# Attention message pass: head weights and the index row moved into PSUM, two-deep accumulation banks, new order of the vector engine's work

A Trainium2 kernel in raw Bass, reviewed for correctness before it was run.

## The reference

~~~python
import numpy as np
import jax
import jax.numpy as jnp
def _softmax(x, axis=-1):
    return jax.nn.softmax(x, axis=axis)
def _gelu(x):
    return jax.nn.gelu(x, approximate=True)
def _silu(x):
    return jax.nn.silu(x)
def _sigmoid(x):
    return jax.nn.sigmoid(x)
def _layernorm(x, axis=-1, eps=1e-05):
    m = jnp.mean(x, axis=axis, keepdims=True)
    v = jnp.var(x, axis=axis, keepdims=True)
    return (x - m) / jnp.sqrt(v + eps)
def _scatter_add(tgt, idx, src, axis=0):
    return tgt.at[idx].add(src)
def _segment_sum(src, seg, n):
    return jax.ops.segment_sum(src, seg, n)
kernel_name = 'mk_gnn_resnorm_d4_gnn_r8_bb08ed'
def setup_inputs(seed: int=0):
    np.random.seed(seed)
    _w = jnp.asarray
    def _rec_inputs():
        import jax
        import jax.numpy as jnp
        _gk = jax.random.key(seed)
        x = -8.776e-05 + 1 * jax.random.normal(jax.random.fold_in(_gk, 1), (1250, 512), jnp.float32)
        src = jax.random.randint(jax.random.fold_in(_gk, 2), (20000,), 0, 1250, jnp.int32)
        dst = jax.random.randint(jax.random.fold_in(_gk, 3), (20000,), 0, 1250, jnp.int32)
        _o = jnp.argsort(dst, stable=True)
        src = src[_o]
        dst = dst[_o]
        edge_type_2 = jax.random.randint(jax.random.fold_in(_gk, 15), (20000,), 0, 2, jnp.int32)
        edge_type_8 = jax.random.randint(jax.random.fold_in(_gk, 16), (20000,), 0, 8, jnp.int32)
        edge_weight = jax.random.uniform(jax.random.fold_in(_gk, 17), (20000,), jnp.float32, 0.0, 0.999999)
        return (x, src, dst, edge_type_2, edge_type_8, edge_weight)
    x, src, dst, edge_type_2, edge_type_8, edge_weight = _rec_inputs()
    def _L0_gnn_setup():
        import jax, jax.numpy as jnp
        import numpy as np
        N_NODES = 1250
        N_EDGES = 20000
        D_FEAT = 512
        OUT_CH = 512
        key = jax.random.key(seed)
        k1, k2, k3, k4 = jax.random.split(key, 4)
        x = jax.random.normal(k1, (N_NODES, D_FEAT), dtype=jnp.float32)
        edge_index = jax.random.randint(k2, (N_EDGES, 2), 0, N_NODES, dtype=jnp.int64)
        W = jax.random.normal(k3, (OUT_CH, 2 * D_FEAT), dtype=jnp.float32) / np.sqrt(2 * D_FEAT)
        b = jax.random.normal(k4, (OUT_CH,), dtype=jnp.float32) * 0.01
        return {'x': x, 'edge_index': edge_index, 'num_local_nodes': N_NODES, 'W': W, 'b': b}
    _L0_gnn_all = _L0_gnn_setup()
    _L0_gnn_in = {k: v for k, v in _L0_gnn_all.items() if k in ('W', 'b')}
    del _L0_gnn_all
    def _L1_gnn_setup():
        import jax, jax.numpy as jnp
        import numpy as np
        N, IN_DIM, H, D, E = (6250, 512, 8, 64, 100000)
        NEG_SLOPE = 0.2
        LN_EPS = 1e-05
        key = jax.random.key(seed)
        ks = jax.random.split(key, 8)
        x = jax.random.normal(ks[0], (N, IN_DIM), dtype=jnp.float32)
        edge_index = jax.random.randint(ks[1], (2, E), 0, N, dtype=jnp.int64)
        edge_type = jax.random.randint(ks[2], (E,), 0, 8, dtype=jnp.int64)
        edge_weight = jax.random.uniform(ks[3], (E,), dtype=jnp.float32)
        W = jax.random.normal(ks[4], (H * D, IN_DIM), dtype=jnp.float32) * (1.0 / np.sqrt(IN_DIM))
        a_src = jax.random.normal(ks[5], (H, D), dtype=jnp.float32) * (1.0 / np.sqrt(D))
        a_dst = jax.random.normal(ks[6], (H, D), dtype=jnp.float32) * (1.0 / np.sqrt(D))
        et_emb = jax.random.normal(ks[7], (8, H), dtype=jnp.float32)
        ln_gamma = jnp.ones((H * D,), dtype=jnp.float32)
        ln_beta = jnp.zeros((H * D,), dtype=jnp.float32)
        return {'x': x, 'edge_index': edge_index, 'edge_type': edge_type, 'edge_weight': edge_weight, 'W': W, 'a_src': a_src, 'a_dst': a_dst, 'et_emb': et_emb, 'ln_gamma': ln_gamma, 'ln_beta': ln_beta}
    _L1_gnn_all = _L1_gnn_setup()
    _L1_gnn_in = {k: v for k, v in _L1_gnn_all.items() if k in ('W', 'a_src', 'a_dst', 'et_emb', 'ln_gamma', 'ln_beta')}
    del _L1_gnn_all
    def _L2_gnn_setup():
        import jax, jax.numpy as jnp
        import numpy as np
        N_NODES = 1250
        N_EDGES = 20000
        IN_DIM = 512
        OUT_DIM = 512
        LN_EPS = 1e-05
        key = jax.random.key(seed)
        k_x, k_src, k_ws, k_wn = jax.random.split(key, 4)
        x = jax.random.normal(k_x, (N_NODES, IN_DIM), dtype=jnp.float32)
        edge_src = jax.random.randint(k_src, (N_EDGES,), 0, N_NODES, dtype=jnp.int32)
        edge_dst = jnp.repeat(jnp.arange(N_NODES, dtype=jnp.int32), N_EDGES // N_NODES)
        deg = jnp.full((N_NODES,), float(N_EDGES // N_NODES), dtype=jnp.float32)
        scale = 1.0 / np.sqrt(IN_DIM)
        W_self = jax.random.normal(k_ws, (OUT_DIM, IN_DIM), dtype=jnp.float32) * scale
        W_neigh = jax.random.normal(k_wn, (OUT_DIM, IN_DIM), dtype=jnp.float32) * scale
        bias = jnp.zeros((OUT_DIM,), dtype=jnp.float32)
        gamma = jnp.ones((OUT_DIM,), dtype=jnp.float32)
        beta = jnp.zeros((OUT_DIM,), dtype=jnp.float32)
        return {'x': x, 'edge_src': edge_src, 'edge_dst': edge_dst, 'deg': deg, 'W_self': W_self, 'W_neigh': W_neigh, 'bias': bias, 'gamma': gamma, 'beta': beta}
    _L2_gnn_all = _L2_gnn_setup()
    _L2_gnn_in = {k: v for k, v in _L2_gnn_all.items() if k in ('W_self', 'W_neigh', 'bias', 'gamma', 'beta')}
    del _L2_gnn_all
    def _L3_gnn_setup():
        import jax, jax.numpy as jnp
        import numpy as np
        NUM_RELATIONS = 2
        NUM_BASES = 30
        HIDDEN = 512
        N_NODES = 1250
        N_EDGES = 20000
        def rgcn_gate_layer(x, row, col, edge_type, basis, att, gate_w, root, bias):
            H = x.shape[1]
            w = jnp.einsum('rb,bio->rio', att, basis)
            x_j = x[col]
            msgs = []
            for r in range(NUM_RELATIONS):
                gate = jax.nn.sigmoid(x_j @ gate_w[r, :, 0])
                msgs.append(gate[:, None] * x_j @ w[r])
            msg = jnp.where((edge_type == 0)[:, None], msgs[0], msgs[1])
            agg = jax.ops.segment_sum(msg, row, num_segments=x.shape[0])
            return agg + x @ root + bias
        key = jax.random.key(seed)
        ks = jax.random.split(key, 16)
        H, R, B = (HIDDEN, NUM_RELATIONS, NUM_BASES)
        bound = 1.0 / np.sqrt(B * H)
        u = lambda k, shape: jax.random.uniform(k, shape, jnp.float32, -bound, bound)
        inp = {'x': jax.random.normal(ks[0], (N_NODES, H), jnp.float32), 'edge_index': jax.random.randint(ks[1], (2, N_EDGES), 0, N_NODES, jnp.int32), 'edge_type': jax.random.randint(ks[2], (N_EDGES,), 0, R, jnp.int32), 'basis1': u(ks[3], (B, H, H)), 'att1': u(ks[4], (R, B)), 'gate_w1': u(ks[5], (R, H, 1)), 'root1': u(ks[6], (H, H)), 'bias1': u(ks[7], (H,)), 'basis2': u(ks[8], (B, H, H)), 'att2': u(ks[9], (R, B)), 'gate_w2': u(ks[10], (R, H, 1)), 'root2': u(ks[11], (H, H)), 'bias2': u(ks[12], (H,))}
        return inp
    _L3_gnn_all = _L3_gnn_setup()
    _L3_gnn_in = {k: v for k, v in _L3_gnn_all.items() if k in ('basis1', 'att1', 'gate_w1', 'root1', 'bias1', 'basis2', 'att2', 'gate_w2', 'root2', 'bias2')}
    del _L3_gnn_all
    return {'x': x, 'src': src, 'dst': dst, 'edge_type_2': edge_type_2, 'edge_type_8': edge_type_8, 'edge_weight': edge_weight, 'L0_gnn_W': _L0_gnn_in['W'], 'L0_gnn_b': _L0_gnn_in['b'], 'L1_gnn_W': _L1_gnn_in['W'], 'L1_gnn_a_src': _L1_gnn_in['a_src'], 'L1_gnn_a_dst': _L1_gnn_in['a_dst'], 'L1_gnn_et_emb': _L1_gnn_in['et_emb'], 'L1_gnn_ln_gamma': _L1_gnn_in['ln_gamma'], 'L1_gnn_ln_beta': _L1_gnn_in['ln_beta'], 'L2_gnn_W_self': _L2_gnn_in['W_self'], 'L2_gnn_W_neigh': _L2_gnn_in['W_neigh'], 'L2_gnn_bias': _L2_gnn_in['bias'], 'L2_gnn_gamma': _L2_gnn_in['gamma'], 'L2_gnn_beta': _L2_gnn_in['beta'], 'L3_gnn_basis1': _L3_gnn_in['basis1'], 'L3_gnn_att1': _L3_gnn_in['att1'], 'L3_gnn_gate_w1': _L3_gnn_in['gate_w1'], 'L3_gnn_root1': _L3_gnn_in['root1'], 'L3_gnn_bias1': _L3_gnn_in['bias1'], 'L3_gnn_basis2': _L3_gnn_in['basis2'], 'L3_gnn_att2': _L3_gnn_in['att2'], 'L3_gnn_gate_w2': _L3_gnn_in['gate_w2'], 'L3_gnn_root2': _L3_gnn_in['root2'], 'L3_gnn_bias2': _L3_gnn_in['bias2']}
def reference(x, src, dst, edge_type_2, edge_type_8, edge_weight, L0_gnn_W, L0_gnn_b, L1_gnn_W, L1_gnn_a_src, L1_gnn_a_dst, L1_gnn_et_emb, L1_gnn_ln_gamma, L1_gnn_ln_beta, L2_gnn_W_self, L2_gnn_W_neigh, L2_gnn_bias, L2_gnn_gamma, L2_gnn_beta, L3_gnn_basis1, L3_gnn_att1, L3_gnn_gate_w1, L3_gnn_root1, L3_gnn_bias1, L3_gnn_basis2, L3_gnn_att2, L3_gnn_gate_w2, L3_gnn_root2, L3_gnn_bias2):
    import jax
    import jax.numpy as jnp
    def _L0_gnn_ref(x, edge_index, num_local_nodes, W, b):
        import jax, jax.numpy as jnp
        import numpy as np
        N_NODES = 1250
        N_EDGES = 20000
        D_FEAT = 512
        OUT_CH = 512
        src = edge_index[:, 0]
        tgt = edge_index[:, 1]
        x_i = x[src]
        x_j = x[tgt]
        x_ij = jnp.concatenate([x_i, x_j], axis=1)
        m_ij = jax.nn.relu(x_ij @ W.T + b)
        out = jax.ops.segment_sum(m_ij, src, num_segments=num_local_nodes)
        return out
    def _L1_gnn_ref(x, edge_index, edge_type, edge_weight, W, a_src, a_dst, et_emb, ln_gamma, ln_beta):
        import jax, jax.numpy as jnp
        import numpy as np
        N, IN_DIM, H, D, E = (6250, 512, 8, 64, 100000)
        NEG_SLOPE = 0.2
        LN_EPS = 1e-05
        n, h_, d_ = (x.shape[0], a_src.shape[0], a_src.shape[1])
        h = (x @ W.T).reshape(n, h_, d_)
        src, dst = (edge_index[0], edge_index[1])
        h_src = h[src]
        e_src = jnp.einsum('ehd,hd->eh', h_src, a_src)
        e_dst = jnp.einsum('ehd,hd->eh', h[dst], a_dst)
        e = jax.nn.leaky_relu(e_src + e_dst, NEG_SLOPE)
        e = e * (1.0 + et_emb[edge_type])
        e = e * edge_weight[:, None]
        e_max = jnp.zeros((n, h_), x.dtype).at[dst].max(e)
        e = jnp.exp(e - e_max[dst])
        e_sum = jnp.zeros((n, h_), x.dtype).at[dst].add(e)
        alpha = e / (e_sum[dst] + 1e-10)
        msg = h_src * alpha[:, :, None]
        out = jnp.zeros((n, h_, d_), x.dtype).at[dst].add(msg).reshape(n, h_ * d_)
        out = out + x
        mu = jnp.mean(out, axis=-1, keepdims=True)
        var = jnp.var(out, axis=-1, keepdims=True)
        return (out - mu) / jnp.sqrt(var + LN_EPS) * ln_gamma + ln_beta
    def _L2_gnn_ref(x, edge_src, edge_dst, deg, W_self, W_neigh, bias, gamma, beta):
        import jax, jax.numpy as jnp
        import numpy as np
        N_NODES = 1250
        N_EDGES = 20000
        IN_DIM = 512
        OUT_DIM = 512
        LN_EPS = 1e-05
        n = x.shape[0]
        h_self = jnp.einsum('nd,od->no', x, W_self)
        neigh_sum = jax.ops.segment_sum(x[edge_src], edge_dst, num_segments=n)
        neigh_mean = neigh_sum / jnp.maximum(deg, 1.0)[:, None]
        h_neigh = jnp.einsum('nd,od->no', neigh_mean, W_neigh)
        h = h_self + h_neigh + bias
        mu = jnp.mean(h, axis=-1, keepdims=True)
        var = jnp.mean(jnp.square(h - mu), axis=-1, keepdims=True)
        h = (h - mu) * jax.lax.rsqrt(var + LN_EPS)
        return h * gamma + beta
    def _L3_gnn_ref(x, edge_index, edge_type, basis1, att1, gate_w1, root1, bias1, basis2, att2, gate_w2, root2, bias2):
        import jax, jax.numpy as jnp
        import numpy as np
        NUM_RELATIONS = 2
        NUM_BASES = 30
        HIDDEN = 512
        N_NODES = 1250
        N_EDGES = 20000
        def rgcn_gate_layer(x, row, col, edge_type, basis, att, gate_w, root, bias):
            H = x.shape[1]
            w = jnp.einsum('rb,bio->rio', att, basis)
            x_j = x[col]
            msgs = []
            for r in range(NUM_RELATIONS):
                gate = jax.nn.sigmoid(x_j @ gate_w[r, :, 0])
                msgs.append(gate[:, None] * x_j @ w[r])
            msg = jnp.where((edge_type == 0)[:, None], msgs[0], msgs[1])
            agg = jax.ops.segment_sum(msg, row, num_segments=x.shape[0])
            return agg + x @ root + bias
        row, col = (edge_index[0], edge_index[1])
        h = jax.nn.relu(rgcn_gate_layer(x, row, col, edge_type, basis1, att1, gate_w1, root1, bias1))
        out = rgcn_gate_layer(h, row, col, edge_type, basis2, att2, gate_w2, root2, bias2)
        return out
    edge_index = jnp.stack([src, dst])
    edge_index_t = jnp.stack([src, dst], axis=1)
    deg = jnp.maximum(jax.ops.segment_sum(jnp.ones(dst.shape, jnp.float32), dst, num_segments=1250), 1.0)
    x = _layernorm(x + _L0_gnn_ref(x, edge_index_t, 1250, L0_gnn_W, L0_gnn_b), axis=-1)
    x = _layernorm(x + _L1_gnn_ref(x, edge_index, edge_type_8, edge_weight, L1_gnn_W, L1_gnn_a_src, L1_gnn_a_dst, L1_gnn_et_emb, L1_gnn_ln_gamma, L1_gnn_ln_beta), axis=-1)
    x = _layernorm(x + _L2_gnn_ref(x, src, dst, deg, L2_gnn_W_self, L2_gnn_W_neigh, L2_gnn_bias, L2_gnn_gamma, L2_gnn_beta), axis=-1)
    x = _layernorm(x + _L3_gnn_ref(x, edge_index, edge_type_2, L3_gnn_basis1, L3_gnn_att1, L3_gnn_gate_w1, L3_gnn_root1, L3_gnn_bias1, L3_gnn_basis2, L3_gnn_att2, L3_gnn_gate_w2, L3_gnn_root2, L3_gnn_bias2), axis=-1)
    return x
_drawn_inputs = setup_inputs
def setup_inputs(seed=0):
    import zlib
    import numpy as np
    out = dict(_drawn_inputs(seed))
    spreads = {'L1_gnn_ln_gamma': (1.0, 0.2),
     'L1_gnn_ln_beta': (0.0, 0.1),
     'L2_gnn_bias': (0.0, 0.1),
     'L2_gnn_gamma': (1.0, 0.2),
     'L2_gnn_beta': (0.0, 0.1)}
    factors = {'L0_gnn_b': 3.003,
     'L3_gnn_basis1': 8.0,
     'L3_gnn_att1': 8.0,
     'L3_gnn_gate_w1': 8.0,
     'L3_gnn_root1': 8.0,
     'L3_gnn_bias1': 8.0,
     'L3_gnn_basis2': 8.0,
     'L3_gnn_att2': 8.0,
     'L3_gnn_gate_w2': 8.0,
     'L3_gnn_root2': 7.226,
     'L3_gnn_bias2': 8.0}
    for name, (base, spread) in spreads.items():
        noise = np.random.default_rng([zlib.crc32(name.encode()), seed]).standard_normal(out[name].shape)
        drawn = base * np.exp(spread * noise) if base else spread * noise
        out[name] = jnp.asarray(drawn.astype(out[name].dtype))
    for name, factor in factors.items():
        out[name] = (out[name] * factor).astype(out[name].dtype)
    return out
~~~

## The kernel before

This version passed the check below.

Parts that the change does not touch are left out, as marked.

~~~python
import concourse.bass as bass
from concourse import mybir
from contextlib import ExitStack
import numpy as np
F32, BF16, I32 = mybir.dt.float32, mybir.dt.bfloat16, mybir.dt.int32
F32R, F16 = mybir.dt.float32r, mybir.dt.float16
ALU, ACT, AX = mybir.AluOpType, mybir.ActivationFunctionType, mybir.AxisListType
P = 128
N, E, D = 1250, 20000, 512
NB = -(-N // P)
NP = NB * P
EP, T = 125, 160
GT = 16
LB = 4
HI, LO = NP >> LB, 1 << LB
KO = HI + LO
PAIRS = E // 256 + NB
SLOTS = 2 * PAIRS
REL = 2
BUCKETS = REL * NB
SRC_PAIRS = -(-((E + BUCKETS * (P - 1)) // P + NB) // 16) * 8
SRC_SLOTS = 2 * SRC_PAIRS
assert SRC_PAIRS * 2 >= (E + BUCKETS * (P - 1)) // P + NB
H, DH = 8, 64
def stage_semaphores(nc, ctx, name):
# ... lines 26 to 30 left out
    def sem(what):
        taken.append(nc.alloc_semaphore(name=f"{name}_{what}_{nc.next_id()}"))
# ... lines 33 to 41 left out
def wait(eng, sem, value):
    if isinstance(value, int) and value <= 0:
        return
    eng.wait_ge(sem, value)
def peeled(eng, n, body, first=1, last=0):
    for i in range(first):
        body(i)
# ... lines 49 to 52 left out
def is_first(i):
    return isinstance(i, int) and i == 0
def lagged(eng, steps, width, works, last=0):
    most = max(lag for lag, _ in works)
    def step(i):
# ... lines 58 to 68 left out
def constants():
# ... lines 70 to 75 left out
    c["iota_hi"] = np.tile(np.arange(HI), (P, 1))
    c["iota_lo"] = np.tile(np.arange(LO), (P, 1))
    c["iota_p"] = np.tile(np.arange(P), (P, 1))
    c["pair_start"] = np.tile(np.arange(SRC_PAIRS) * 256, (P, 1))
    c["iota_slot"] = np.tile(np.arange(SRC_SLOTS), (P, 1))
# ... lines 81 to 88 left out
    c["block_head"] = on_his(np.tile(((m % hb == 0) & (m > 0))[:, None] * 1.0, (1, P)))
# ... lines 90 to 96 left out
CONSTS, CAT = constants()
# ... lines 98 to 103 left out
BASES = 30
BCH = 4
BW = 4096
class Basis:
    PIECES = D * D // BCH // BW
    STEPS = PIECES // 2
# ... lines 110 to 113 left out
    def begin(self, ctx, sem):
        nc, K = self.nc, BCH * BASES
        sb = lambda n, s, d: ctx.enter_context(nc.sbuf_tensor(f"{self.name}_{n}", s, d))
# ... lines 117 to 119 left out
        self.ps = ctx.enter_context(nc.psum_tensor(f"{self.name}_ps", [P, 4, D], F32))
# ... lines 121 to 140 left out
    def start_multiply(self, pe):
        pe.wait_ge(self.mixed, 16 * BCH * REL)
    def multiply(self, pe, i, k):
        pe.wait_ge(self.loaded[k], (i + 1) * (16 * BCH))
        for s in range(2):
# ... lines 146 to 152 left out
    def store(self, act):
        def step(i):
            for k in range(2):
                wait(act, self.stored[k], i * 64)
                for s in range(2):
                    act.wait_ge(self.used, i * 4 + (k * 2 + s + 1))
                    self.nc.scalar.copy(self.wout[:, k, s, :], self.ps[:, k * 2 + s, :]).then_inc(self.moved, 1)
                act.wait_ge(self.moved, i * 4 + (k * 2 + 2))
                for q in range(4):
# ... lines 162 to 167 left out
def sort_edges(nc, name, C, identb, key, packed, pair_block, block_f, pos_p, pos_s, value):
    with ExitStack() as ctx:
        sb = lambda n, s, d: ctx.enter_context(nc.sbuf_tensor(f"{name}_{n}", s, d))
# ... lines 171 to 186 left out
        with ExitStack() as c1:
            sem = stage_semaphores(nc, c1, name)
            pt = c1.enter_context(nc.psum_tensor(f"{name}_pT", [KO, 2, 8, 128], BF16))
            pc = c1.enter_context(nc.psum_tensor(f"{name}_pC", [HI, GT, LO], F32))
            pe_ = c1.enter_context(nc.psum_tensor(f"{name}_pE", [EP, 4, 4, 128], F32))
# ... lines 192 to 196 left out
            G = T // GT
            @block.vector
            def _(v):
# ... lines 200 to 204 left out
                link(nc.vector.tensor_copy(lof[:, :], ti[:, :]))
                def build(g, _):
                    for f, iota, a, n in ((hif, "iota_hi", 0, HI), (lof, "iota_lo", HI, LO)):
                        nc.vector.tensor_tensor(
                            onehot[:, bass.ds(g * GT, GT), a:a + n],
                            C.f(iota, EP).unsqueeze(1).to_broadcast([EP, GT, n]),
                            f[:, bass.ds(g * GT, GT)].unsqueeze(2).to_broadcast([EP, GT, n]), ALU.is_equal,
                        ).then_inc(onehots_ready, 1)
                def rank(g, _):
                    for u in range(GT):
# ... lines 215 to 217 left out
                        nc.vector.scalar_tensor_tensor(
                            eqtmp[:, u % 4, :], pe_[:, u // 4, u % 4, 0:EP], 2.0,
                            C.f("earlier", EP)[:, 0:EP], ALU.is_equal, ALU.mult,
                            accum_out=rankin[:, bass.ds(g * GT + u, 1)]).then_inc(ranked, 1)
                lagged(v, G, 1, [(0, build), (2, rank)])
            @block.tensor
            def _(pe):
# ... lines 225 to 239 left out
                def compare(g, _):
                    pe.wait_ge(moved, g * 3 + 2)
                    for u in range(GT):
# ... lines 243 to 246 left out
                        if u % 4 == 3:
                            ins.then_inc(compared, 1)
                lagged(pe, G, 1, [(0, turn), (1, compare)])
            @block.scalar
            def _(act):
# ... lines 252 to 259 left out
        with ExitStack() as c1:
            sem = stage_semaphores(nc, c1, name)
            ps = c1.enter_context(nc.psum_tensor(f"{name}_pS", [HI, 4], F32))
            pp = c1.enter_context(nc.psum_tensor(f"{name}_pP", [P, PAIRS], F32))
            pg = c1.enter_context(nc.psum_tensor(f"{name}_pG", [EP, 2, GT, 2, LO], F32))
# ... lines 265 to 270 left out
            def _(v):
# ... lines 272 to 277 left out
                v.wait_ge(summed, 1)
                link(nc.vector.tensor_scalar(smalli[:, 0:1], ps[:, 0:1], 255.0, None, ALU.add))
                link(nc.vector.tensor_scalar(smalli[:, 1:2], smalli[:, 0:1], 8, 8,
                                             ALU.logical_shift_right, ALU.logical_shift_left))
                nc.vector.tensor_copy(small[:, 2:3], smalli[:, 1:2]).then_inc(pads_ready, 1)
                v.wait_ge(summed, 2)
                link(nc.vector.tensor_copy(small[:, 4:6], ps[:, 1:3]))
                link(nc.vector.tensor_tensor(small[:, 3:4], small[:, 4:5], small[:, 5:6], ALU.add))
                nc.vector.tensor_scalar(atleast[:, :], C.f("pair_start", HI)[:, 0:PAIRS], small[:, 5:6], None,
# ... lines 287 to 296 left out
                with v.Fori(0, T // GT // 2) as g:
                    for w in range(2):
                        v.wait_ge(gathered, g * 2 + (w + 1))
                        nc.vector.tensor_tensor(
                            tmp[:, :, :, :], pg[:, w, :, :, :],
                            onehot[:, bass.ds(g * 2 * GT + w * GT, GT), HI:KO].unsqueeze(2).to_broadcast([EP, GT, 2, LO]),
                            ALU.mult).then_inc(taken, 1)
                        v.wait_ge(taken, g * 2 + (w + 1))
# ... lines 305 to 319 left out
            def _(pe):
                pe.wait_ge(tot_ready, 1)
                total = inc[:, LO - 1, T - 1:T]
                nc.tensor.matmul(ps[:, 0:1], C.f("same_block", HI), total, start=True, stop=True
                                 ).then_inc(summed, 1)
                pe.wait_ge(pads_ready, 1)
                nc.tensor.matmul(ps[:, 1:2], C.f("lower_in_block", HI), total, start=True, stop=True)
                nc.tensor.matmul(ps[:, 2:3], C.f("first_of_lower_block", HI), small[:, 2:3],
                                 start=True, stop=True).then_inc(summed, 1)
                pe.wait_ge(pairs_ready, 1)
# ... lines 330 to 343 left out
def bucket_edges(nc, name, C, key, rel, packed, pair_block, tile_bucket, tile_bank, bucket_end, pos_p, pos_s, value):
    with ExitStack() as ctx:
        sb = lambda n, s, d: ctx.enter_context(nc.sbuf_tensor(f"{name}_{n}", s, d))
# ... lines 347 to 364 left out
        pC = ctx.enter_context(nc.psum_tensor(f"{name}_pC", [P, 2, BUCKETS], F32))
# ... lines 366 to 368 left out
        def _(v):
# ... lines 370 to 376 left out
            nc.vector.memset(upto[:, 0:1], 0.0)
            link(nc.vector.tensor_tensor(mine[:, :, :], C.f("iota_p", EP)[:, 0:BUCKETS].unsqueeze(2).to_broadcast([EP, BUCKETS, T]),
                                         bucket[:, :].unsqueeze(1).to_broadcast([EP, BUCKETS, T]), ALU.is_equal))
            link(nc.vector.tensor_tensor_scan(before[:, :, :].rearrange("p b t -> p (b t)"),
                                              mine[:, :, :].rearrange("p b t -> p (b t)"),
# ... lines 382 to 406 left out
            link(nc.vector.tensor_tensor(before[:, :, :], before[:, :, :],
                                         shift[:, :].unsqueeze(2).to_broadcast([EP, BUCKETS, T]), ALU.add))
            link(nc.vector.tensor_tensor(mine[:, :, :], mine[:, :, :], before[:, :, :], ALU.mult))
            link(nc.vector.tensor_reduce(bucket[:, :], mine[:, :, :].rearrange("p b t -> p t b"), AX.X, ALU.add))
# ... lines 411 to 415 left out
            link(nc.vector.tensor_tensor(
                atleast[:, :, :], C.f("pair_start", 1).unsqueeze(1).to_broadcast([1, NB - 1, SRC_PAIRS]),
                start[0:1, 1:NB, 0].unsqueeze(2).to_broadcast([1, NB - 1, SRC_PAIRS]), ALU.is_ge))
            link(nc.vector.tensor_reduce(block_of[:, :], atleast[:, :, :].rearrange("p b j -> p j b"), AX.X, ALU.add))
            nc.vector.tensor_copy(pair_block, block_of[:, :])
# ... lines 421 to 423 left out
            link(nc.vector.tensor_tensor(
                tile_after[:, :, :], C.f("iota_slot", 1).unsqueeze(1).to_broadcast([1, BUCKETS - 1, SRC_SLOTS]),
                first_tile[:, 1:BUCKETS].unsqueeze(2).to_broadcast([1, BUCKETS - 1, SRC_SLOTS]), ALU.is_ge))
            link(nc.vector.tensor_reduce(bucket_of[:, :], tile_after[:, :, :].rearrange("p b j -> p j b"), AX.X, ALU.add))
            link(nc.vector.tensor_copy(tile_bucket, bucket_of[:, :]))
# ... lines 429 to 436 left out
def place_edges(nc, name, C, slots, pos_p, pos_s, value, extra, sorted_out, basis=None):
    values = [0] if extra is None else [0, 1]
    RING, STEP = 4, 8 if basis is None else T // Basis.STEPS
    with ExitStack() as c1:
        sem = stage_semaphores(nc, c1, name)
        onp = c1.enter_context(nc.sbuf_tensor(f"{name}_onehot_p", [EP, RING, P], F32))
        ons = c1.enter_context(nc.sbuf_tensor(f"{name}_onehot_s", [EP, RING, 2, slots], F32))
        po = c1.enter_context(nc.psum_tensor(f"{name}_pO", [P, 2, D], F32))
# ... lines 445 to 456 left out
        def _(v):
            if basis:
                basis.clear_mix()
            def step(i):
                for u in range(STEP):
                    k = u % RING
                    t = i * STEP + u
                    wait(v, placed, i * STEP + (u + 1 - RING))
                    nc.vector.tensor_scalar(onp[:, k, :], C.f("iota_p", EP), pos_p[:, bass.ds(t, 1)], None,
                                            ALU.is_equal)
                    if extra is not None:
                        nc.vector.tensor_scalar(ons[:, k, 1, :], C.f("iota_slot", EP)[:, 0:slots], pos_s[:, bass.ds(t, 1)],
                                                extra[:, bass.ds(t, 1)], ALU.is_equal, ALU.mult)
                    nc.vector.tensor_scalar(ons[:, k, 0, :], C.f("iota_slot", EP)[:, 0:slots], pos_s[:, bass.ds(t, 1)],
                                            value[:, bass.ds(t, 1)], ALU.is_equal, ALU.mult).then_inc(built, 1)
            peeled(v, T // STEP, step)
            v.wait_ge(placed, T)
            for n in values:
                nc.vector.tensor_copy(sorted_out[n], po[:, n, 0:slots])
        @block.tensor
        def _(pe):
            def step(i, first=False, last=False):
                for u in range(STEP):
                    pe.wait_ge(built, i * STEP + (u + 1))
                    for n in values:
                        ins = nc.tensor.matmul(po[:, n, 0:slots], onp[:, u % RING, :], ons[:, u % RING, n, :],
                                               start=first and u == 0, stop=last and u == STEP - 1)
                    ins.then_inc(placed, 1)
                    if basis and u % (STEP // 2) == STEP // 2 - 1:
                        if first and u < STEP // 2:
                            basis.start_multiply(pe)
                        basis.multiply(pe, i, u // (STEP // 2))
            step(0, first=True)
            with pe.Fori(1, T // STEP - 1) as i:
                step(i)
            step(T // STEP - 1, last=True)
def flat(ap):
    return ap.rearrange("p a n -> p (a n)")
BODYP = 8
NSTEP = PAIRS // BODYP
def attention_pass(nc, name, C, table, idx, loc, pair_block, acc, weight, side):
    ns = H + 1
    with ExitStack() as ctx:
        sb = lambda n, s, d: ctx.enter_context(nc.sbuf_tensor(f"{name}_{n}", s, d))
        ps = lambda n, s, d: ctx.enter_context(nc.psum_tensor(f"{name}_{n}", s, d))
        sem = stage_semaphores(nc, ctx, name)
        rows = sb("rows", [P, BODYP, 2, D], F32)
        ohr = sb("onehot_ring", [P, 4, 2, P], F32)
        pS, pN = ps("pS", [P, 4, D], F32), ps("pN", [P, 4, D], F32)
        got = [sem(f"got{q}") for q in range(BODYP)]
        zeroed, built, weighted = sem("zeroed"), sem("onehot_built"), sem("weighted")
        summed, added, nadded = sem("summed"), sem("added"), sem("nadded")
        block = ctx.enter_context(nc.Block())
        @block.gpsimd
        def _(pool):
            for j in range(PAIRS):
                q = j % BODYP
                wait(pool, summed, j + 1 - BODYP)
                for s in range(2):
                    pool.indirect_dma_start(rows[:, q, s, :], None, table,
                                            bass.IndirectOffsetOnAxis(idx[:, j * 2 + s:j * 2 + s + 1], 0)).then_inc(got[q], 16)
        @block.vector
        def _(v):
            nc.vector.memset(acc[:, :, :], 0.0).then_inc(zeroed, 1)
            nc.vector.memset(side[:, :, :], 0.0).then_inc(zeroed, 1)
            v.wait_ge(zeroed, 2)
            def build(i, u):
                wait(v, summed, i * BODYP + (u - 3))
                nc.vector.tensor_tensor(
                    ohr[:, u % 4, :, :], C.f("iota_p").unsqueeze(1).to_broadcast([P, 2, P]),
                    loc[:, bass.ds(i * 16 + u * 2, 2)].unsqueeze(2).to_broadcast([P, 2, P]),
                    ALU.is_equal).then_inc(built, 1)
            def multiply(i, u):
                v.wait_ge(got[u], (i + 1) * 32)
                r = rows[:, u, :, :].rearrange("p s (h d) -> p s h d", h=H)
                nc.vector.tensor_tensor(
                    r, r, weight[:, bass.ds(i * 16 + u * 2, 2), 0:H].unsqueeze(3).to_broadcast([P, 2, H, DH]),
                    ALU.mult).then_inc(weighted, 1)
            def accumulate(i, u):
                j = i * BODYP + u
                b = v.value_load(pair_block[0:1, bass.ds(j, 1)], min_val=0, max_val=NB - 1)
                v.wait_ge(summed, j + 1)
                wait(v, added, j)
                a = flat(acc[:, bass.ds(b, 1), :])
                nc.vector.tensor_tensor(a, pS[:, u % 4, :], a, ALU.add).then_inc(added, 1)
                wait(v, nadded, j)
                a = flat(side[:, bass.ds(b, 1), :])
                nc.vector.tensor_tensor(a, pN[:, u % 4, 0:ns], a, ALU.add).then_inc(nadded, 1)
            lagged(v, NSTEP, BODYP, [(0, build), (0, multiply), (2, accumulate)], last=1)
        @block.tensor
        def _(pe):
            def scatter(i, u):
                j = i * BODYP + u
                pe.wait_ge(built, j + 1)
                pe.wait_ge(weighted, j + 1)
                wait(pe, nadded, j - 3)
                wait(pe, added, j - 3)
                for s in range(2):
                    nc.tensor.matmul(pS[:, u % 4, :], ohr[:, u % 4, s, :], rows[:, u, s, :],
                                     start=s == 0, stop=s == 1)
                    ins = nc.tensor.matmul(
                        pN[:, u % 4, 0:ns], ohr[:, u % 4, s, :],
                        weight[:, bass.ds(i * 16 + (u * 2 + s), 1), :].rearrange("p a h -> p (a h)"),
                        start=s == 0, stop=s == 1)
                ins.then_inc(summed, 1)
            lagged(pe, NSTEP, BODYP, [(0, scatter)], last=1)
CH = ((0, 512), (512, 1024), (1024, NP))
def count_edges(nc, name, C, loc, dst, tile_bucket, tile_bank, bucket_end, counts):
    RING, U = 4, 8
    with ExitStack() as ctx:
        sb = lambda n, s, d: ctx.enter_context(nc.sbuf_tensor(f"{name}_{n}", s, d))
        sem = stage_semaphores(nc, ctx, name)
        iota = sb("iota", [P, NP], F16)
        iota_lo = sb("iota_lo", [P, P], F16)
        zero = sb("zero", [P, D], F32)
        ohs, ohd = sb("onehot_s", [P, RING, P], F16), sb("onehot_d", [P, RING, NP], F16)
        pA = ctx.enter_context(nc.psum_tensor(f"{name}_pA", [P, 2, 3 * D], F32))
        iota_ready, zeroed, built, done, taken, emptied = (
            sem("iota_ready"), sem("zeroed"), sem("built"), sem("done"), sem("taken"), sem("emptied"))
        block = ctx.enter_context(nc.Block())
        @block.vector
        def _(v):
            nc.vector.memset(zero[:, :], 0.0).then_inc(zeroed, 1)
            nc.vector.tensor_copy(iota_lo[:, :], C.f("iota_p"))
            for c in range(NB):
                ins = nc.vector.tensor_scalar(iota[:, c * P:(c + 1) * P], C.f("iota_p"), float(c * P), None, ALU.add)
            ins.then_inc(iota_ready, 1)
            v.wait_ge(iota_ready, 1)
            def build(i, u):
                t = i * U + u
                wait(v, done, t + 2 - RING)
                nc.vector.tensor_scalar(ohs[:, u % RING, :], iota_lo[:, :], loc[:, bass.ds(t, 1)], None, ALU.is_equal)
                nc.vector.tensor_scalar(ohd[:, u % RING, :], iota[:, :], dst[:, bass.ds(t, 1)], None, ALU.is_equal
                                        ).then_inc(built, 1)
            lagged(v, SRC_SLOTS // U, U, [(0, build)])
        @block.tensor
        def _(pe):
            pe.sem_inc(done, 1)
            def step(i):
                group = bass.ds(i * U, U)
                _, turn = nc.values_load_multi_w_load_instructions(
                    tile_bucket[0:1, group], (mybir.EngineType.PE,), min_val=1, max_val=BUCKETS,
                    skip_runtime_bounds_check_because="a sum of as many comparisons")
                _, bank = nc.values_load_multi_w_load_instructions(
# ... lines 601 to 628 left out
def store_counts(nc, name, ident, counts, both, by_target):
    with ExitStack() as ctx:
        sb = lambda n, s, d: ctx.enter_context(nc.sbuf_tensor(f"{name}_{n}", s, d))
# ... lines 632 to 634 left out
        pT = ctx.enter_context(nc.psum_tensor(f"{name}_pT", [P, 2, 3, D], F32))
        added, laid, moved, moved_last = sem("added"), sem("laid"), sem("moved"), sem("moved_last")
        stored = [sem(f"stored{k}") for k in range(2)]
        block = ctx.enter_context(nc.Block())
# ... lines 639 to 657 left out
        def _(v):
            for k in range(BUCKETS):
                b, r = k // REL, k % REL
                if r == 0:
                    wait(v, stored[b % 2], b // 2 * 32)
                    nc.vector.tensor_tensor(total[:, b % 2, :], counts[:, b, 0, :], counts[:, b, 1, :], ALU.add
                                            ).then_inc(added, 1)
                v.wait_ge(laid, k + 1)
                nc.vector.tensor_copy(turned[:, b % 2, r, 2 * D:NP], pT[:, k % 2, 2, 0:NP - 2 * D]).then_inc(moved_last, 1)
        @block.sync
        def _(sp):
            for b in range(NB):
                rows = slice(b * P, (b + 1) * P)
                sp.wait_ge(added, b + 1)
                sp.dma_start(both[rows, :], total[:, b % 2, :].bitcast(F32)).then_inc(stored[b % 2], 16)
                sp.wait_ge(moved, (b + 1) * REL)
                sp.wait_ge(moved_last, (b + 1) * REL)
                sp.dma_start(by_target[rows, :], turned[:, b % 2, :, :].rearrange("p r n -> p (r n)").bitcast(F32)
                             ).then_inc(stored[b % 2], 16)
            for k in range(2):
                sp.wait_ge(stored[k], NB // 2 * 32)
def edge_convolution(nc, name, C, identb, p_parts, q_table, idx, loc, pair_block, acc):
    RING, FR = BODYP, mybir.dt.float32r
    with ExitStack() as ctx:
        sb = lambda n, s, d: ctx.enter_context(nc.sbuf_tensor(f"{name}_{n}", s, d))
        ps = lambda n, s, d: ctx.enter_context(nc.psum_tensor(f"{name}_{n}", s, d))
        sem = stage_semaphores(nc, ctx, name)
        rows = sb("rows", [P, RING, 2, D], F32)
        ohb = sb("onehot_bf16", [P, 4, 2, P], BF16)
        ohf = sb("onehot_f32", [P, RING, 2, P], F32)
        ohT = sb("onehotT", [P, 2, 2, P], FR)
        pT = ps("pT", [P, 2, 8, P], BF16)
        pP = ps("pP", [P, 2, 2, D], F32)
        pS = ps("pS", [P, 2, D], F32)
        got = [sem(f"got{q}") for q in range(RING)]
        built, turned, turned_out, widened = (
            sem("onehot_built"), sem("turned"), sem("turned_out"), sem("onehot_widened"))
        looked, summand, relued, summed, added = sem("looked"), sem("summand"), sem("relued"), sem("summed"), sem("added")
        block = ctx.enter_context(nc.Block())
        @block.gpsimd
        def _(pool):
            for j in range(SRC_PAIRS):
                q = j % RING
                wait(pool, summed, j + 1 - RING)
                for s in range(2):
                    pool.indirect_dma_start(rows[:, q, s, :], None, q_table,
                                            bass.IndirectOffsetOnAxis(idx[:, j * 2 + s:j * 2 + s + 1], 0)).then_inc(got[q], 16)
        @block.vector
        def _(v):
            def build(i, u):
                j = i * BODYP + u
                wait(v, turned, j - 3)
                wait(v, widened, j - 3)
                nc.vector.tensor_tensor(
                    ohb[:, u % 4, :, :], C.f("iota_p").unsqueeze(1).to_broadcast([P, 2, P]),
                    loc[:, bass.ds(i * 16 + u * 2, 2)].unsqueeze(2).to_broadcast([P, 2, P]),
                    ALU.is_equal).then_inc(built, 1)
            def add(i, u):
                v.wait_ge(got[u], (i + 1) * 32)
                v.wait_ge(looked, i * BODYP + (u + 1))
                nc.vector.tensor_tensor(rows[:, u, :, :], rows[:, u, :, :], pP[:, u % 2, :, :],
                                        ALU.add).then_inc(summand, 1)
            def accumulate(i, u):
                j = i * BODYP + u
                b = v.value_load(pair_block[0:1, bass.ds(j, 1)], min_val=0, max_val=NB - 1)
                v.wait_ge(summed, j + 1)
                wait(v, added, j)
                a = flat(acc[:, bass.ds(b, 1), :])
                nc.vector.tensor_tensor(a, pS[:, u % 2, :], a, ALU.add).then_inc(added, 1)
            lagged(v, SRC_PAIRS // BODYP, BODYP, [(0, build), (2, add), (4, accumulate)])
        @block.scalar
        def _(act):
            def evacuate(i, u):
                j = i * BODYP + u
                act.wait_ge(turned, j + 1)
                wait(act, looked, j - 1)
# ... lines 734 to 736 left out
            def relu(i, u):
                act.wait_ge(summand, i * BODYP + (u + 1))
                nc.scalar.activation(rows[:, u, :, :], rows[:, u, :, :], ACT.Relu).then_inc(relued, 1)
            lagged(act, SRC_PAIRS // BODYP, BODYP, [(0, evacuate), (2, relu)])
        @block.tensor
        def _(pe):
            def turn(i, u):
                j = i * BODYP + u
                pe.wait_ge(built, j + 1)
                wait(pe, turned_out, j - 1)
# ... lines 747 to 749 left out
            def look(i, u):
                j = i * BODYP + u
                b = pe.value_load(pair_block[0:1, bass.ds(j, 1)], min_val=0, max_val=NB - 1)
                pe.wait_ge(turned_out, j + 1)
# ... lines 754 to 759 left out
            def scatter(i, u):
                j = i * BODYP + u
                pe.wait_ge(widened, j + 1)
                pe.wait_ge(relued, j + 1)
                wait(pe, added, j - 1)
                for s in range(2):
                    ins = nc.tensor.matmul(pS[:, u % 2, :], ohf[:, u, s, :], rows[:, u, s, :],
                                           start=s == 0, stop=s == 1)
                ins.then_inc(summed, 1)
            lagged(pe, SRC_PAIRS // BODYP, BODYP, [(0, turn), (1, look), (3, scatter)])
UPPER = -1 << 12
class BlockChain:
# ... lines 772 to 775 left out
    def end(self):
        if self.length is None:
            self.length = self.count
        assert self.length == self.count
    def __call__(self, ins):
        self.count += 1
# ... lines 782 to 785 left out
class Normal:
    def __init__(self, nc, ctx, sem, name, per_block):
        sb = lambda n, w: ctx.enter_context(nc.sbuf_tensor(f"{name}_{n}", [P, w], F32))
# ... lines 789 to 806 left out
def node_stage(nc, name, X, ident, prepare, n_stats, weights, save, targets, narrow=None,
               keep_xT=None, ahead=None):
    nw = len(weights)
    with ExitStack() as ctx:
        sb = lambda n, s, d: ctx.enter_context(nc.sbuf_tensor(f"{name}_{n}", s, d))
# ... lines 812 to 818 left out
        pt = ctx.enter_context(nc.psum_tensor(f"{name}_pT", [P, 4, P], F32))
        py = ctx.enter_context(nc.psum_tensor(f"{name}_pY", [P, 2, nw, D], F32))
        pn = ctx.enter_context(nc.psum_tensor(f"{name}_pN", [P, 2, nn], F32)) if narrow else None
# ... lines 822 to 883 left out
        def _(pe):
            def turn(b, k):
# ... lines 886 to 889 left out
                ins.then_inc(transposed, 1)
            def multiply(b, k):
                pe.wait_ge(xcopied, b + 1)
                if n_dve:
# ... lines 894 to 905 left out
            def step(i):
                for k in range(2):
                    turn(i * 2 + k, k)
                    if k or not is_first(i):
                        multiply(i * 2 + (k - 1), 1 - k)
            peeled(pe, NB // 2, step, 2)
            multiply(NB - 1, 1)
        @block.scalar
        def _(act):
# ... lines 915 to 948 left out
        def _(sp):
            with sp.Fori(0, NB // 2) as i:
                for k in range(2):
# ... lines 952 to 956 left out
                    for w in tabled:
                        sp.dma_start(targets[w][bass.ds(rows, P), :], yr[:, k, w, :]).then_inc(stored[k], 16)
            for k in range(2):
                sp.wait_ge(stored[k], NB // 2 * 16 * len(tabled))
class Normal3:
    def __init__(self, nc, ctx, sem, name, n_stats):
        sb = lambda n, w: ctx.enter_context(nc.sbuf_tensor(f"{name}_{n}", [P, NB, n_stats, w], F32))
# ... lines 964 to 989 left out
def project_nodes(nc, name, ident, rows, split, own, gate_w=None, norm=None, ahead=None):
    nw = len(split) + 1
    with ExitStack() as ctx:
        sb = lambda n, s, d: ctx.enter_context(nc.sbuf_tensor(f"{name}_{n}", s, d))
# ... lines 994 to 996 left out
        pt = ctx.enter_context(nc.psum_tensor(f"{name}_pT", [P, 4, P], F32))
        py = ctx.enter_context(nc.psum_tensor(f"{name}_pY", [P, 2, nw, D], F32))
        pn = ctx.enter_context(nc.psum_tensor(f"{name}_pN", [P, 2, REL], F32)) if gate_w is not None else None
# ... lines 1000 to 1035 left out
        def _(pe):
            def turn(b):
# ... lines 1038 to 1042 left out
                ins.then_inc(turned, 1)
            def multiply(b):
                k = b % 2
                pe.wait_ge(copied, b + 1)
# ... lines 1047 to 1087 left out
def aggregate(nc, name, relations, count_rows, parts, finish, n_stats, fetch=(), aside=None, result=None):
    K = relations * NB
    with ExitStack() as ctx:
        sb = lambda n, s, d: ctx.enter_context(nc.sbuf_tensor(f"{name}_{n}", s, d))
        sem = stage_semaphores(nc, ctx, name)
        number = sb("number", [P, 2, K, P], F32R)
        pA = ctx.enter_context(nc.psum_tensor(f"{name}_pA", [P, 4, D], F32))
# ... lines 1095 to 1152 left out
class TurnWeights:
    def __init__(self, nc, name, ident, pairs):
        self.nc, self.name, self.ident, self.pairs = nc, name, ident, pairs
    def begin(self, ctx, sem):
        nc = self.nc
        self.raw = ctx.enter_context(nc.sbuf_tensor(f"{self.name}_raw", [P, 2, 4, D], F32))
        self.pt = ctx.enter_context(nc.psum_tensor(f"{self.name}_pT", [P, 2, 4, P], F32))
# ... lines 1160 to 1182 left out
GS = 4
# ... lines 1184 to 1189 left out
def edge_scores(nc, name, C, identb, est, edt, src_lo, src_block, loc, pair_block, es_out, ed_out,
                emb, types, weight, factor):
    U = 4
    STEPS = SLOTS // GS // U
    with ExitStack() as ctx:
        sb = lambda n, s, d: ctx.enter_context(nc.sbuf_tensor(f"{name}_{n}", s, d))
        ps = lambda n, s, d: ctx.enter_context(nc.psum_tensor(f"{name}_{n}", s, d))
# ... lines 1197 to 1209 left out
        ES, ED = GS * NB * H, GS * H
# ... lines 1211 to 1233 left out
        def _(v):
# ... lines 1235 to 1237 left out
            v.sem_inc(tables, 1)
            def build(i, u):
                wait(v, turned, i * U + (u - 1))
                s = bass.ds((i * U + u) * GS, GS)
# ... lines 1242 to 1251 left out
            def mask(i, u):
# ... lines 1253 to 1258 left out
                nc.vector.tensor_tensor(
                    mine[:, u % 2, :, :, :],
                    pl[:, u % 2, 0:ES].rearrange("p (s b h) -> p s h b", h=H, b=NB),
                    ohb[:, u, :, :].unsqueeze(2).to_broadcast([P, GS, H, NB]), ALU.mult).then_inc(masked, 1)
            def take(i, u):
                g = i * U + u
# ... lines 1265 to 1325 left out
EC = H + 1
L = SLOTS // PAIRS * P
def attention_weights(nc, name, C, es, ed, factor, loc, block_f, wt, turner):
    with ExitStack() as ctx:
        sb = lambda n, s, d: ctx.enter_context(nc.sbuf_tensor(f"{name}_{n}", s, d))
# ... lines 1331 to 1344 left out
        pT = ctx.enter_context(nc.psum_tensor(f"{name}_pT", [P, 5, D], F32))
        pt_small = ctx.enter_context(nc.psum_tensor(f"{name}_pSmall", [P, D], F32))
# ... lines 1347 to 1468 left out
def gnn(nc, ins, consts, out):
    dram = lambda n, s: nc.dram_tensor(n, s, F32, kind="Internal").ap()
# ... lines 1471 to 1474 left out
    VECS = ["L0_gnn_b", "L1_gnn_ln_gamma", "L1_gnn_ln_beta", "L2_gnn_bias", "L2_gnn_gamma", "L2_gnn_beta",
            "L3_gnn_bias1", "L3_gnn_bias2"]
    with ExitStack() as top:
        keep = lambda n, s, d: top.enter_context(nc.sbuf_tensor(n, s, d))
        C = Const(keep("const_table", [P, CONSTS.shape[1]], F32))
# ... lines 1480 to 1490 left out
        with ExitStack() as ctx:
            sb = lambda n, s, d: ctx.enter_context(nc.sbuf_tensor(n, s, d))
# ... lines 1493 to 1526 left out
            with ExitStack() as c1:
                counts = c1.enter_context(nc.sbuf_tensor("counts", [P, NB, REL, NP], F32))
                dst = c1.enter_context(nc.sbuf_tensor("dst_of_src", [P, SRC_SLOTS], F32))
                with ExitStack() as c2:
                    itmp = c2.enter_context(nc.sbuf_tensor("unpack_src", [P, 2, SRC_SLOTS], I32))
# ... lines 1532 to 1542 left out
        V = {n: vec[:, k, :] for k, n in enumerate(VECS)}
        W = [keep(f"weights{n}", [P, 4, D], F32) for n in range(3)]
# ... lines 1545 to 1549 left out
        with ExitStack() as ctx:
            sem = stage_semaphores(nc, ctx, "load")
            itmp = ctx.enter_context(nc.sbuf_tensor("unpack_tmp", [P, 2, SLOTS], I32))
# ... lines 1553 to 1556 left out
            a_in = ctx.enter_context(nc.sbuf_tensor("a_in", [P, 4, 2], F32))
            a_heads = ctx.enter_context(nc.sbuf_tensor("a_by_head", [P, 4, 2, H], F32))
            pW = ctx.enter_context(nc.psum_tensor("pScoreW", [P, 4, 2 * H], F32))
# ... lines 1560 to 1599 left out
            def _(v):
# ... lines 1601 to 1605 left out
                nc.vector.tensor_tensor(
                    a_heads[:, :, :, :],
                    C.f("head_of_feature").rearrange("p (c h) -> p c h", c=4).unsqueeze(2).to_broadcast([P, 4, 2, H]),
                    a_in[:, :, :].unsqueeze(3).to_broadcast([P, 4, 2, H]), ALU.mult).then_inc(a_spread, 1)
                unpack(link, nc, packed["dst"][:, :], itmp, loc["dst"],
                       [(idx["h"][:, :], SH1, 2047), (src_block[:, :], SH1 + 7, 15), (src_lo[:, :], SH1, P - 1),
# ... lines 1612 to 1617 left out
        with ExitStack() as ctx:
            p_parts = [ctx.enter_context(nc.sbuf_tensor(f"p_{n}", [P, NB, D], mybir.dt.float32r))
# ... lines 1620 to 1631 left out
        with ExitStack() as ctx:
            es, ed, factor = (ctx.enter_context(nc.sbuf_tensor(f"edge_{n}", [P, SLOTS, H], F32))
# ... lines 1634 to 1649 left out
        with ExitStack() as ctx:
            s_inv = stage_semaphores(nc, ctx, "n2")("inverse")
            shifted = ctx.enter_context(nc.sbuf_tensor("x_plus_beta", [P, NB, D], F32))
            inverse = ctx.enter_context(nc.sbuf_tensor("inverse_sums", [P, NB, H], F32))
# ... lines 1654 to 1686 left out
        aggregate(nc, "e2", 1, lambda b: edges_to[:, b * P:(b + 1) * P].rearrange("(k p) n -> p k n", p=P), parts,
                  (mean_and_own, shift_mean, norm_mean), 2, fetch=rel_weights(0), aside=add_beta)
        def project(l, rows, term):
            project_nodes(nc, f"n{3 + l}", C.f("ident"), of(rows), [(W[r], *parts[r], r) for r in range(REL)],
                          (W[2], term, of(held)), gate_w=gate_w[:, l, :, :])
# ... lines 1692 to 1713 left out
_INS = ["x", "src", "dst", "edge_type_2", "edge_type_8", "edge_weight", "L0_gnn_W", "L0_gnn_b", "L1_gnn_W",
# ... lines 1715 to 1718 left out
def kernel(**inputs):
# ... lines 1720 to 1725 left out
    consts = nc.dram_tensor("constants", CONSTS.shape, _mybir.dt.float32, kind="ExternalInput").ap()
    for name in _INS:
        a = _np.ascontiguousarray(inputs[name])
        arrays[f"in_{name}"] = a
        aps[name] = nc.dram_tensor(f"in_{name}", a.shape, _mybir.dt.from_np(a.dtype), kind="ExternalInput").ap()
    out = nc.dram_tensor("out", (N, D), _mybir.dt.float32, kind="ExternalOutput").ap()
# ... lines 1732 to 1735 left out
~~~

## The change

The per-edge head weights and the `iota_p` row are copied once into three PSUM banks. The two large elementwise operations of `build` and `multiply` then take one operand from PSUM and one from SBUF, instead of both from SBUF. To free those banks, the accumulators `pS` and `pN` shrink from four banks each to two, and the matmuls' waits tighten to match. The vector engine now accumulates pair j-2 before it multiplies pair j, so that a bank is returned to TensorE earlier.

~~~diff
--- before.py
+++ after.py
@@ -501,11 +501,17 @@
         ps = lambda n, s, d: ctx.enter_context(nc.psum_tensor(f"{name}_{n}", s, d))
         sem = stage_semaphores(nc, ctx, name)
         rows = sb("rows", [P, BODYP, 2, D], F32)
         ohr = sb("onehot_ring", [P, 4, 2, P], F32)
-        pS, pN = ps("pS", [P, 4, D], F32), ps("pN", [P, 4, D], F32)
+        pS, pN = ps("pS", [P, 2, D], F32), ps("pN", [P, 2, D], F32)
+        PER = D // H
+        BANKS = -(-SLOTS // PER)
+        pW = ps("pW", [P, BANKS, PER, H], F32)
+        assert SLOTS * H + P <= BANKS * D
+        pI = pW[:, BANKS - 1, SLOTS - (BANKS - 1) * PER:PER, :].rearrange("p s h -> p (s h)")[:, 0:P]
         got = [sem(f"got{q}") for q in range(BODYP)]
         zeroed, built, weighted = sem("zeroed"), sem("onehot_built"), sem("weighted")
+        in_psum = sem("in_psum")
         summed, added, nadded = sem("summed"), sem("added"), sem("nadded")
         block = ctx.enter_context(nc.Block())
         @block.gpsimd
         def _(pool):
@@ -518,45 +524,51 @@
         @block.vector
         def _(v):
             nc.vector.memset(acc[:, :, :], 0.0).then_inc(zeroed, 1)
             nc.vector.memset(side[:, :, :], 0.0).then_inc(zeroed, 1)
+            for k in range(BANKS):
+                n = min(PER, SLOTS - k * PER)
+                nc.vector.tensor_copy(pW[:, k, 0:n, :], weight[:, k * PER:k * PER + n, 0:H]).then_inc(in_psum, 1)
+            nc.vector.tensor_copy(pI, C.f("iota_p")).then_inc(in_psum, 1)
             v.wait_ge(zeroed, 2)
+            v.wait_ge(in_psum, BANKS + 1)
             def build(i, u):
                 wait(v, summed, i * BODYP + (u - 3))
                 nc.vector.tensor_tensor(
-                    ohr[:, u % 4, :, :], C.f("iota_p").unsqueeze(1).to_broadcast([P, 2, P]),
+                    ohr[:, u % 4, :, :], pI.unsqueeze(1).to_broadcast([P, 2, P]),
                     loc[:, bass.ds(i * 16 + u * 2, 2)].unsqueeze(2).to_broadcast([P, 2, P]),
                     ALU.is_equal).then_inc(built, 1)
             def multiply(i, u):
                 v.wait_ge(got[u], (i + 1) * 32)
                 r = rows[:, u, :, :].rearrange("p s (h d) -> p s h d", h=H)
                 nc.vector.tensor_tensor(
-                    r, r, weight[:, bass.ds(i * 16 + u * 2, 2), 0:H].unsqueeze(3).to_broadcast([P, 2, H, DH]),
+                    r, r, pW[:, :, :, :].rearrange("p k s h -> p (k s) h")[:, bass.ds(i * 16 + u * 2, 2), :]
+                    .unsqueeze(3).to_broadcast([P, 2, H, DH]),
                     ALU.mult).then_inc(weighted, 1)
             def accumulate(i, u):
                 j = i * BODYP + u
                 b = v.value_load(pair_block[0:1, bass.ds(j, 1)], min_val=0, max_val=NB - 1)
                 v.wait_ge(summed, j + 1)
                 wait(v, added, j)
                 a = flat(acc[:, bass.ds(b, 1), :])
-                nc.vector.tensor_tensor(a, pS[:, u % 4, :], a, ALU.add).then_inc(added, 1)
+                nc.vector.tensor_tensor(a, pS[:, u % 2, :], a, ALU.add).then_inc(added, 1)
                 wait(v, nadded, j)
                 a = flat(side[:, bass.ds(b, 1), :])
-                nc.vector.tensor_tensor(a, pN[:, u % 4, 0:ns], a, ALU.add).then_inc(nadded, 1)
-            lagged(v, NSTEP, BODYP, [(0, build), (0, multiply), (2, accumulate)], last=1)
+                nc.vector.tensor_tensor(a, pN[:, u % 2, 0:ns], a, ALU.add).then_inc(nadded, 1)
+            lagged(v, NSTEP, BODYP, [(0, build), (2, accumulate), (0, multiply)], last=1)
         @block.tensor
         def _(pe):
             def scatter(i, u):
                 j = i * BODYP + u
                 pe.wait_ge(built, j + 1)
                 pe.wait_ge(weighted, j + 1)
-                wait(pe, nadded, j - 3)
-                wait(pe, added, j - 3)
+                wait(pe, nadded, j - 1)
+                wait(pe, added, j - 1)
                 for s in range(2):
-                    nc.tensor.matmul(pS[:, u % 4, :], ohr[:, u % 4, s, :], rows[:, u, s, :],
+                    nc.tensor.matmul(pS[:, u % 2, :], ohr[:, u % 4, s, :], rows[:, u, s, :],
                                      start=s == 0, stop=s == 1)
                     ins = nc.tensor.matmul(
-                        pN[:, u % 4, 0:ns], ohr[:, u % 4, s, :],
+                        pN[:, u % 2, 0:ns], ohr[:, u % 4, s, :],
                         weight[:, bass.ds(i * 16 + (u * 2 + s), 1), :].rearrange("p a h -> p (a h)"),
                         start=s == 0, stop=s == 1)
                 ins.then_inc(summed, 1)
             lagged(pe, NSTEP, BODYP, [(0, scatter)], last=1)
~~~

## The check

The check is the build for the chip, then a run in the instruction-level simulator with its race detector on. The run must end, and the outputs must be finite and agree with the reference within bounds. The ways it can end:

A. it passes
B. a data race: two accesses to the same memory (SBUF, PSUM or DRAM) that nothing orders, a PSUM bank conflict among them
C. a semaphore race: a wait that different increments can meet, or an increment or clear that is not ordered with a wait and can change what the wait sees
D. deadlock or hang: instructions wait on each other for ever, whether the build finds the cycle, the simulator stops, or the run times out
E. NaN or inf turns up in an output or on the way
F. wrong values: finite, but they differ from the reference by more than the check allows
G. a read of memory that was never written or still holds another tile's data, or an access out of bounds
H. the build refuses the kernel: no space, an operand or instruction that the hardware rules do not allow, or a check of the builder such as low-precision accumulation
I. the chip stops the program with an error

## The review, before the run

Sizes first. `PAIRS` = 78 + 10 = 88, `SLOTS` = 176, `PER` = 64, `BANKS` = 3 and `NSTEP` = 11.

**PSUM space.** `pS` takes 2 banks, `pN` 2 and `pW` 3, so 7 of 8. The old version held all 8, so nothing else can be live around this stage.

**Layout of pW.** The copies fill 64, 64 and 48 slots. `pI` is slots 48:64 of bank 2, which is 16·8 = 128 words. The assert is met exactly: 1408 + 128 = 1536. Copied weights and `pI` do not overlap. Merging `(k s)` is legal because 64·8 = 512 is the stride of k. The largest dynamic slice starts at 10·16 + 14 = 174 and ends at 176, inside the copied part. Slices start at even slots, so none crosses a bank.

**Initialisation.** `in_psum` receives 3 + 1 increments, and `v.wait_ge(in_psum, BANKS + 1)` waits for all 4 before the first `build` or `multiply`. Only VectorE touches `pW`, and nothing writes it later. No unwritten word is read: `pN` is read only at `0:ns`, which the matmul writes.

**pS and pN reuse.** Scatter j writes bank j%2, last used by j-2. `wait(pe, added, j - 1)` and `wait(pe, nadded, j - 1)` require accumulates 0..j-2 to be complete, which is exactly enough for depth two. `BODYP` = 8 is even, so `u % 2` agrees with j%2 across trips. `accumulate` waits for `summed` ≥ j+1 before reading.

**Bank conflicts.** Each `D`-wide fp32 slice is one whole bank. TensorE writes one pair of banks while VectorE reads the other pair or `pW`. Each accumulation group has its bank to itself, so `start=s == 0` clears no other group's bits.

**onehot ring.** It is still four deep. `build` j waits for `summed` ≥ j-3, so scatter j-4 is done.

**rows.** The gather waits for `summed` ≥ j-7 before refilling slot q. `got[u]` grows by 32 per trip and is waited at (i+1)·32. `weighted` stands between the in-place multiply and the matmul. None of this changed.

**Deadlock.** VectorE runs build(j), accumulate(j-2), multiply(j). Accumulate(j-2) needs scatter(j-2), which needs built and weighted j-1, both issued in step j-2. It also needs `added` and `nadded` ≥ j-3, from accumulate(j-4), also issued in step j-2. Nothing needed comes later in VectorE's order. At j=2, scatter 0 needs only step 0. The tail drains pairs 86 and 87 with every build and multiply already issued.

**Helper.** `lagged` takes the maximum lag with `max(lag for lag, _ in works)`, so it does not appear to need the works sorted by lag. Its body is not shown, and this is the first call whose works are out of lag order.

**Operand rules.** The Trainium skill's PSUM page allows a VectorE instruction at most one tensor input from PSUM. `build` takes `pI` and SBUF `loc`; `multiply` takes SBUF `r` and `pW`; `accumulate` takes `pS` or `pN` and an SBUF accumulator. All comply. PSUM writes are fp32, a 4-byte dtype as that page requires. PSUM as second input already appears in `edge_convolution` with `pP`. The broadcast patterns keep their number of dimensions.

**Same-engine hazards.** Updates to `acc` and `side` remain ordered by `wait(v, added, j)` and `wait(v, nadded, j)`, and the memsets by `zeroed`.

**Stage boundaries.** VectorE now writes PSUM at once on entry. The old code already wrote `acc` and issued gathers into `rows` immediately, so it relied on the same block boundary.

**Numerics.** fp32 copies keep the values, and the accumulates keep their order in j.

The least trusted place is the register-held offset into PSUM in `multiply`, `[:, bass.ds(i * 16 + u * 2, 2), :]` on a rearranged view. Dynamic slices of access patterns exist elsewhere, as in `targets[w][bass.ds(rows, P), :]`, and the skill's PSUM page describes register-held PSUM offsets reaching the chip. No rule shown forbids it.

Chances: A 93%, B 2%, C 0.5%, D 1%, E 0.5%, F 1%, G 0.5%, H 1%, I 0.5%.

Forecast: A.

## The result

The version passed the check. It also gave the right result on a Trainium2 chip.

## Which parts matter

Each of these was run through the same check:

- the change without its part at lines 522 to 523 (from `v.wait_ge(zeroed, 2)`) of the kernel before: read memory that it had not written, or went out of bounds ("RuntimeError: Attempt to read data for psum tensor e1_pW (id: 31) accessed memory that's potentially conflicting with /   - w2_pT (line 1166, ")
- the change without its part at lines 541 to 545 (from `nc.vector.tensor_tensor(a, pS[:, u % 4, :], a, ALU.add).then_inc(added`) of the kernel before: was refused by the build ("IndexError: index 2 for dimension 1 is out of range [0, 2) for [128, 2, 512]. Note bass does not support negative indexing. /   line 63, in lagged: peeled(eng, steps, step, first=1 + most // width, last=last) /   line 48, in peeled: body(i)")
- the change without its part at lines 552 to 558 (from `wait(pe, nadded, j - 3)`) of the kernel before: was refused by the build ("IndexError: index 2 for dimension 1 is out of range [0, 2) for [128, 2, 512]. Note bass does not support negative indexing. /   line 63, in lagged: peeled(eng, steps, step, first=1 + most // width, last=last) /   line 48, in peeled: body(i)")

## Why

The version passed the check and also gave the right result on the chip. The riskiest places hold for the following reasons.

**The new PSUM operand is written before it is read.** `pW` has 3 banks of 64 slots by 8 heads. `SLOTS` is 176, so the loop `for k in range(BANKS)` copies 64, 64 and 48 slots. `pI` is the remaining 16 slots of the last bank, 16·8 = 128 words, exactly `P`. The four instructions each add one to `in_psum`, and `v.wait_ge(in_psum, BANKS + 1)` waits for all four before the first `build`.

The run without the part at lines 522 to 523 shows that the reads depend on this. It stopped on a read of `e1_pW` that was "potentially conflicting with" `w2_pT`. Those bytes still counted as an earlier tensor's until the copies took them over. From the diff, the part left out covers the copies and the wait together. Dropping only the wait was not run.

**The reads stay inside the copied part.** The largest slice in `multiply` starts at slot 10·16 + 14 = 174 and takes two slots, so it ends at 176, where `pI` begins. Each slice starts at an even slot and 64 is even, so no slice crosses a bank.

**The accumulators are two deep everywhere.** `pS` and `pN` have two banks, and both engines must index them with `u % 2`. The two runs that left out the vector part or the tensor part were refused with "index 2 for dimension 1 is out of range [0, 2)". A left-over `u % 4` cannot get past the build here, because the index is a Python integer.

**The waits match the depth.** Scatter j writes the bank last read by accumulate j-2. `wait(pe, added, j - 1)` and `wait(pe, nadded, j - 1)` ask for accumulates 0 to j-2. With `j - 3` left in place and the indices changed, these two waits alone would let the matmul overwrite a bank still waiting to be read. In the new order scatter j's wait on `weighted` also needs multiply(j), which stands behind accumulate(j-2) in VectorE's program, so the two waits may not be the only thing that orders the reuse. That mix was not run, because the tensor-part run stopped at the index before the waits could matter.

**The tighter waits do not close a cycle.** In VectorE's order, step j issues build(j), accumulate(j-2), multiply(j). Accumulate(j-2) waits for scatter(j-2), which needs `built` and `weighted` of j-1, both issued in step j-2. That scatter also needs `added` of j-3, the last of which comes from accumulate(j-4), also in step j-2. Everything needed stands earlier in VectorE's program. By the same count the old order, with multiply before accumulate, would also be free of a cycle; that was not run on its own.

**The operands obey the engine's rule.** The PSUM page of the Trainium skill says that a VectorE instruction given two PSUM tensor inputs reads the second as zeros, without an error. `build` pairs `pI` with SBUF `loc`, `multiply` pairs SBUF `rows` with `pW`, and `accumulate` pairs one PSUM bank with an SBUF accumulator. The matmul still reads `weight` from SBUF.

The evidence does not settle whether each wait is needed separately, nor what the new order of works gains in time.

## On a chip

This version gave the right result on a Trainium2 chip, so that question is closed for the run made. In general, a PSUM collision depends on two engines meeting in time in one bank and quadrant, and the skill's PSUM page says the hardware raises an error and does not stall; here the code's waits on `added`, `nadded` and `summed` keep the accumulator banks apart.

## The review in hindsight

The forecast was right. The deciding steps were the count of `in_psum` (four increments against `BANKS + 1`) and the reuse argument for `pS` and `pN`, "which is exactly enough for depth two". The layout arithmetic, 1408 + 128 = 1536, and the largest slice's end at 176 closed the out-of-bounds question.

One step was thinner than it read. Under "Stage boundaries" the early PSUM write on entry was justified by the old code's early accesses to `acc` and `rows`. Those are SBUF. The old stage's first PSUM write was a matmul held behind `built` and `weighted`, while the new copies write PSUM near the start of VectorE's program. The run without the copies shows that this PSUM did hold an earlier stage's tensor, `w2_pT`. The conclusion was correct, and the pass confirms it, but the analogy did not by itself show PSUM to be free.

## What to carry to other kernels

When a ring of buffers gets shallower, change three things together: the index in the producer, the index in the consumer, and the producer's wait, which must ask for the use one ring depth earlier unless another wait already orders the reuse. A missed index that is a Python integer is refused by the build where it runs past the new depth, as here, but the wait has to be counted by hand. When an operand is moved into PSUM, check that all its words are copied and waited for before the first read, and that no VectorE instruction ends up with two PSUM tensor inputs, of which the skill's PSUM page says the second is read as zeros without an error.
